# A change to a kernel

A Trainium2 kernel in raw Bass. Each change is traced through the code before it is run; then its result is given, and at the end why.

## The inputs

From the reference program:

~~~python
kernel_name = 'mk_vit_tower_d1_tok_img4096_r4_70a930'
~~~

The reference program's inputs, by name, type and shape:

~~~text
x: float32 [16, 128, 64, 2]
L0_tok_log_dt: float32 [128]
L0_tok_B: float32 [128, 64, 2]
L0_tok_inv_A_real: float32 [128, 64]
L0_tok_A_imag: float32 [128, 64]
L0_attn_Wq: float32 [1024, 1024]
L0_attn_bq: float32 [1024]
L0_attn_Wk: float32 [1024, 1024]
L0_attn_bk: float32 [1024]
L0_attn_Wv: float32 [1024, 1024]
L0_attn_bv: float32 [1024]
L0_attn_Wo: float32 [1024, 1024]
L0_attn_bo: float32 [1024]
L0_ffn_gate_q: int32 [2752, 1024]
L0_ffn_gate_scale: float32 [2752]
L0_ffn_gate_A: float32 [1024, 32]
L0_ffn_gate_B: float32 [32, 2752]
L0_ffn_up_q: int32 [2752, 1024]
L0_ffn_up_scale: float32 [2752]
L0_ffn_up_A: float32 [1024, 32]
L0_ffn_up_B: float32 [32, 2752]
L0_ffn_down_q: int32 [1024, 2752]
L0_ffn_down_scale: float32 [1024]
L0_ffn_down_A: float32 [2752, 32]
L0_ffn_down_B: float32 [32, 1024]
~~~

## The kernel

This version passes the check below. Parts that the changes do not touch are left out, as marked.

~~~python
import math
from contextlib import ExitStack
import concourse.bass as bass
from concourse import mybir
F32 = mybir.dt.float32
F32R = mybir.dt.float32r
F16 = mybir.dt.float16
BF16 = mybir.dt.bfloat16
I32 = mybir.dt.int32
ALU = mybir.AluOpType
ACT = mybir.ActivationFunctionType
X = mybir.AxisListType.X
# ... lines 13 to 456 left out
                normalised(dve, u - 2)
                nc.vector.reciprocal(rs[u % 2][:, 0:1], std[u % 2][:]).then_inc(s_rs, 1)
            def normalise(u):
                dve.wait_ge(s_rs, u + 1)
                ts(nrm[u % 2], tok[u % 2][:], minus_mean[u % 2][:], rs[u % 2][:, 0:1], ALU.add, ALU.mult).then_inc(s_nrd, 1)
            def low(u, tiles=slice(0, KT), done=0):
                dve.wait_ge(s_hi, u + 1 + done)
                tt(xn_lo[:, tiles, :].rearrange("p k (c h) -> p k c h", h=H)[:, :, :, channels(u)],
                   pn[:, tiles, :].rearrange("p k (c h) -> p k c h", h=UH),
                   xn_hi[:, tiles, :].rearrange("p k (c h) -> p k c h", h=H)[:, :, :, channels(u)], ALU.subtract).then_inc(s_lo, 1)
            slices(0)
            for k in range(-1, UNITS + 3):
                if each(-1, k):
                    second_factor(k + 1)
                    made = second_power(k + 1, 0)
                if each(2, k):
                    inverse(k - 2)
                    if k - 2 in by_dve:
                        normalise(k - 2)
                if each(-1, k):
                    power(k + 1, 0, made)
                if k == UNITS:
                    mean(k - 1)
                if each(3, k):
                    if k - 3 < UNITS - 1:
                        low(k - 3)
                    else:
                        first.low(nc, dve, 0, 1)
                        for part in two:
                            low(k - 3, slice(part * KT // 2, (part + 1) * KT // 2), part)
                if each(-1, k):
                    made = second_power(k + 1, 1)
                if k in (-1, 0):
                    tables(1, k + 1)
                if each(-2, k):
                    slices(k + 2)
                if 7 <= k < 11:
                    first.find_big_quarter(nc, dve, chain, 0, k - 7)
                if k == UNITS - 3:
                    first.find_scale(nc, dve, chain, 0)
                if each(-1, k):
                    power(k + 1, 1, made)
                if each(1, k) and k < UNITS:
                    mean(k - 1)
                if k == UNITS - 1:
                    first.low(nc, dve, 0, 0)
    return sems
HEADS, HD = 32, 32
HPT = P // HD
CH = 512
NCH = TOK // CH
BPC = CH // H
W_TOP = 2.0 ** 4
V_TOP = 2.0 ** -1
P_TOP = 2.0 ** 5
VG = 2
VGROUPS = KT // VG
VW = VG * P
VPAIRS = C // 2
STEPS = KT * NCH
V_LEAD = 3
V_STEPS = VGROUPS * VPAIRS - V_LEAD
R = 32
I = 2752
IT = -(-I // P)
FULL = I // P
REST = I - FULL * P
HB = FULL * 2 * P + P
Q_ZERO, Q_STEP, LR_SCALE = 7.5, 0.005, 0.02
PAIRS = NCH // 2
BPP = C // PAIRS
KH = KT // 2
JOBS = [(0, 0), (1, 0), (FULL, 0), (FULL, 1)] + [(i, 0) for i in range(2, FULL)] + [(i, 1) for i in range(FULL)]
KINDS = ["half" if i == FULL else "whole" if g < 2 else "seven" for g, (i, _) in enumerate(JOBS)]
SEVENS = 4
SECOND = SEVENS + FULL - 2
TWICE = (6, 12, 18)
KD = 10
# ... lines 535 to 541 stand in the diff
    def __init__(self, half, whole, seven):
        self.value, self.ends, count = {}, [], 0
        for g, kind in enumerate(KINDS):
            for name in {"half": half, "whole": whole, "seven": seven}[kind]:
                count += 1
                self.value[g, name] = count
            self.ends.append(count)
        self.total = count
    def __call__(self, g, name):
        return self.value[g, name]
    def end(self, g):
        return self.ends[g]
PROD = Events(("a", "b"), ("gate_a", "up_a", "gate_b", "up_b"), ("p1", "p6", "p5", "p2", "p7", "p3", "p4"))
READ = Events(("gate_a", "up_a", "gate_b", "up_b"), ("gate_a", "up_a", "gate_b", "up_b"),
              ("w1", "v", "w3", "x5", "w2", "gate_a", "x7", "gate_b", "up_a"))
LOWS = Events(("a", "b"), ("gate_a", "up_a", "gate_b", "up_b"), ("gate_a", "gate_b", "up_b", "up_a"))
TERM = Events(("a", "b"), ("gate_a", "up_a", "gate_b", "up_b"), ("gate_a",))
SNAP = Events((), (), ("gate", "up"))
class Rooms:
    def __init__(self, nc):
        self.nc, self.base = nc, -(-nc.sbuf_base // 32) * 32
        at, self.start = self.base, {}
        for name, size in (("x_hi", 32768), ("x_lo", 32768), ("w", 16384), ("wv", 16384), ("raw_v", 8192), ("raw", 8192),
                           ("v2", 16384), ("v1", 16384), ("bob", 4096), ("v0", 16384), ("prob", 16384), ("probt", 8192),
                           ("qk", 4096), ("ot", 4096), ("extra", 8192), ("small", 3936)):
            self.start[name] = at
            at += size
        self.end = at
        assert at <= nc.sbuf_usable_end, at
    def put(self, name, shape, dt, room, skip=0):
        return self.nc.alloc_sbuf_tensor_at(name, shape, dt, offset=self.start[room] + skip)
    def filler(self, room, until, skip=0):
        at, end = self.start[room] + skip, self.start[until] if until else self.end
        def take(name, shape, dt=F32):
            nonlocal at
            size = math.prod(shape[1:]) * (2 if dt == F16 else 4)
            here, at = at, at + -(-size // 32) * 32
            assert at <= end, (name, at, end)
            return self.nc.alloc_sbuf_tensor_at(name, shape, dt, offset=here)
        return take
class First:
    def __init__(self, nc, rooms, small):
        self.w = rooms.put("w_qk", [P, 2, 2, 2, D], F16, "w")
        self.wv = rooms.put("w_v", [P, 2, 2, KT * VW], F16, "wv")
        self.raw, self.raw_v = rooms.put("w_raw", [P, 2, D], F32, "raw"), rooms.put("wv_raw", [P, KT * VW], F32, "raw_v")
        self.all_v = small("wv_all", [P, P])
        self.big_v, self.low_v, self.scale_v = (small("wv_" + n, [P, 1]) for n in ("big", "pow", "scale"))
        self.back_v, self.quarters = small("wv_back", [P, VGROUPS]), small("wv_quarters", [P, 4])
        self.bias, self.top, self.put_v = small("b_qkv", [P, 3, KT]), small("b_top", [P, 3, KT]), small("bv_scaled", [P, KT])
        self.big_dram = nc.dram_tensor("wv_bigs", (VGROUPS, P), F32, kind="Internal").ap()
        self.s_bias, self.s_raw, self.s_raw_v, self.s_big_v, self.s_put_v, self.s_all_v, self.s_scale_v, self.s_hi_v, self.s_lo_v = (
            nc.alloc_semaphore("w_" + n)
            for n in ("bias", "raw", "raw_v", "big_v", "put_v", "all_v", "scale_v", "hi_v", "lo_v"))
    def exchange(self, sp, g):
        sp.wait_ge(self.s_big_v, g + 1)
        sp.dma_start(self.big_dram[g:g + 1, :].rearrange("o p -> p o"), self.big_v[:]).then_inc(self.s_put_v, 16)
        sp.wait_ge(self.s_put_v, 16 * (g + 1))
        sp.dma_start(self.all_v[:], self.big_dram[g:g + 1, :].broadcast_to([P, P])).then_inc(self.s_all_v, 16)
    def find_tops(self, nc, dve, chain):
        dve.wait_ge(self.s_bias, 16)
        chain.after(nc.vector.scalar_tensor_tensor(self.top[:], self.bias[:], -1.0, self.bias[:], ALU.mult, ALU.max))
        chain.mark(nc.vector.tensor_scalar(self.top[:, 0:2, :], self.top[:, 0:2, :], 1.0 / HD, None, ALU.mult))
        chain.after(nc.vector.tensor_scalar(self.top[:, 2, :], self.top[:, 2, :], 1.0 / 512, None, ALU.mult))
    def find_big(self, nc, dve, chain, g):
        dve.wait_ge(self.s_raw_v, 16 * (g + 1))
        chain.after(nc.vector.tensor_reduce(self.big_v[:], self.raw_v[:], X, ALU.max, apply_absolute_value=True))
        nc.vector.scalar_tensor_tensor(self.big_v[:], self.big_v[:], self.top[:, 2, 2 * g:2 * g + 1], self.top[:, 2, 2 * g + 1:2 * g + 2],
                                       ALU.max, ALU.max).then_inc(self.s_big_v, 1)
    def find_big_quarter(self, nc, dve, chain, g, q):
        cols = slice(q * KT * VW // 4, (q + 1) * KT * VW // 4)
        if q == 0:
            dve.wait_ge(self.s_raw_v, 16 * (g + 1))
        chain.after(nc.vector.tensor_reduce(self.quarters[:, q:q + 1], self.raw_v[:, cols], X, ALU.max, apply_absolute_value=True))
        if q == 3:
            chain.after(nc.vector.tensor_reduce(self.big_v[:], self.quarters[:], X, ALU.max))
            nc.vector.scalar_tensor_tensor(self.big_v[:], self.big_v[:], self.top[:, 2, 2 * g:2 * g + 1], self.top[:, 2, 2 * g + 1:2 * g + 2],
                                           ALU.max, ALU.max).then_inc(self.s_big_v, 1)
    def find_scale(self, nc, dve, chain, g):
# ... lines 620 to 642 left out
def layer(nc, t, out, first, rooms, small, xn_hi, xn_lo, ident, mask, h0_dram):
# ... lines 644 to 711 left out
    dsum = [[put(f"hid_sum{k}{part}", [P, KD, P], F16, room, at + 2560 * part) for part in two]
            for k, (room, at) in enumerate((("probt", 0), ("w", 11008), ("v0", 11008), ("v1", 11008)))]
    f1 = put("hid_f1", [P, KD, P], F32, "probt", 5120)
    f3 = put("hid_f3", [P, KD, P], F32, "wv", 40960)
# ... lines 716 to 731 left out
    with ExitStack() as st:
        st.enter_context(nc.psum_tensor("acc_and_low_room", [P, 5, CH], F32))
        f2_room = st.enter_context(nc.psum_tensor("hid_f2", [P, 3 * CH], F32))
        f2 = f2_room[:, 0:KD * P].rearrange("p (k t) -> p k t", t=P)
# ... lines 736 to 758 left out
    s_dprod, s_dread, s_dfirst, s_half = (sem("f_" + n) for n in ("dprod", "dread", "dfirst", "half"))
# ... lines 760 to 762 left out
    s_l1, s_l2, s_l3, s_l4 = (sem(f"f_level_sum{n}") for n in (1, 2, 3, 4))
# ... lines 764 to 779 left out
    def dprod(q, name):
        return len(DOWN_PROD) * (q - PLAIN_PAIRS) + DOWN_PROD.index(name) + 1
    def dread(q, name):
        return len(DOWN_READ) * (q - PLAIN_PAIRS) + DOWN_READ.index(name) + 1
    def hid_part(n, k, part):
        return parts[n % 4][:, 0:FULL * 2 * P].rearrange("p (i a t) -> p i a t", a=2, t=P)[:, k, part, :]
    def hid_half(n, k, part):
        return parts[n % 4][:, 0:FULL * 2 * P].rearrange("p (i a t) -> p i a t", a=2, t=P)[:, KD * k:KD * (k + 1), part, :]
    def hid_piece(n, k, h, part):
        return piece(hid_half(n, k, part), h)
    def level_block(k, b, i):
        return levels[KD * k + i][:, b * CH:(b + 1) * CH]
    def level_sum(n, i):
        if n == 2:
            return level_block(0, 1, i)
        at = (1, 3, 4).index(n) * KD + i
        return (x2_hi, x2_lo)[at // 16][:, at // 2 % KT, D + at % 2 * CH:D + (at % 2 + 1) * CH]
    def piece(room, h):
        return room[:, KD // 2 * h:KD // 2 * (h + 1), :]
# ... lines 799 to 805 left out
    def _(sp):
# ... lines 807 to 987 left out
        for q in range(DP):
            next_residual(2 * q)
            if q + 2 < DP:
                if q >= PLAIN_PAIRS:
# ... lines 992 to 995 left out
                if q >= PLAIN_PAIRS:
# ... lines 997 to 1010 left out
    def _(pool):
# ... lines 1012 to 1027 left out
        tt = nc.gpsimd.tensor_tensor
# ... lines 1029 to 1052 left out
            gate1, gate2, up1, up2 = (q16[LOADS[g] % 2][:, m, at * KH * P:(at + 1) * KH * P] for m in two for at in two)
            sum1, sum2, sum3, sum4 = (qsum[g % 2][:, k, :] for k in four)
            pool.wait_ge(s_q, LOADS[g] + 1)
            pool.wait_ge(s_prod, PROD.end(g - 2))
            chain.after(tt(sum1, up1, up2, ALU.add))
            chain.after(tt(sum2, sum1, gate1, ALU.subtract))
            chain.mark(tt(sum3, gate1, up1, ALU.subtract))
            tt(sum4, gate2, sum2, ALU.subtract).then_inc(s_qsum, 1)
        def low_hidden(g, c):
            pool.wait_ge(s_hhi, 2 * g + 2 - c)
            hi, lo = hid_at(g, c)
            tt(lo, us[g % 2][c][:].rearrange("p (n t) -> p n t", t=H), hi, ALU.subtract).then_inc(s_hlo, 1)
        def convert_levels(i):
            pool.wait_ge(s_lraw, 16 * (i + 1))
            nc.gpsimd.tensor_scalar(levels[i], levels_raw[:], Q_ZERO, None, ALU.subtract).then_inc(s_lev, 1)
        for n in range(2, C):
            residual(n)
            if n in (10, 11):
                pool.wait_ge(s_adlo, 1)
                pool.wait_ge(s_xlo, BPP)
                if n == 11:
                    pool.wait_ge(s_blo, 4)
                sum_one(0, 2 * n - 20)
                sum_one(0, 2 * n - 19)
            if n in (12, 13):
                sum_three(0, 2 * n - 24)
                sum_three(0, 2 * n - 23)
        level = 0
        for g in range(NJ):
            pool.wait_ge(s_xlo, C)
            if g > SEVENS:
                low_hidden(g - 1, 1)
                low_hidden(g - 1, 0)
            if SEVENS <= g + 1 < NJ:
                level_sums(g + 1)
            if g == 1:
                for k in range(KH):
                    low_four(0, k)
            if SEVENS <= g < SEVENS + 4 * KH:
                p, k = sum_at(g)
                if (g - SEVENS) % 4 == 0:
                    sum_one(p, k)
                    sum_three(p, k)
                if (g - SEVENS) % 4 == 2:
                    low_two(p, k)
                if (g - SEVENS) % 4 == 3:
                    low_four(p, k)
            if g > SECOND:
                for _ in range(2 if g - SECOND in TWICE else 1):
                    if level < IT:
                        convert_levels(level)
                        level += 1
        low_hidden(NJ - 1, 1)
        low_hidden(NJ - 1, 0)
        def residual_and_term(n):
            pool.wait_ge(s_h1d, 16 * (n + 1))
            pool.wait_ge(s_lrt, 2 * n + 2)
            tt(lrt[n % 2][:], lrt[n % 2][:], h1d[:], ALU.add).then_inc(s_sum, 1)
        def hid_one(q, h):
            pool.wait_ge(s_parts[(2 * q + 1) % 4], 16 * ((2 * q + 1) // 4 + 1))
            if q > PLAIN_PAIRS:
                pool.wait_ge(s_dl[0], q - PLAIN_PAIRS)
                pool.wait_ge(s_f2, q - PLAIN_PAIRS)
            to = piece(f1, h)
            chain.after(tt(to, hid_piece(2 * q + 1, 0, h, 0), hid_piece(2 * q + 1, 1, h, 0), ALU.add))
            chain.after(tt(to, to, hid_piece(2 * q + 1, 0, h, 1), ALU.add))
            tt(to, to, hid_piece(2 * q + 1, 1, h, 1), ALU.add).then_inc(s_f1, 1)
        def hid_three(q, h):
            pool.wait_ge(s_parts[2 * q % 4], 16 * (2 * q // 4 + 1))
            if q > PLAIN_PAIRS:
                pool.wait_ge(s_dl[2], q - PLAIN_PAIRS)
            to = piece(f3, h)
            chain.after(tt(to, hid_piece(2 * q, 0, h, 0), hid_piece(2 * q + 1, 0, h, 0), ALU.subtract))
            chain.after(tt(to, to, hid_piece(2 * q, 0, h, 1), ALU.add))
            tt(to, to, hid_piece(2 * q + 1, 0, h, 1), ALU.subtract).then_inc(s_f3, 1)
        pool.wait_ge(s_prod, PROD.total)
        for i in range(KD):
            tt(level_sum(3, i), level_block(1, 1, i), level_block(0, 1, i), ALU.subtract).then_inc(s_l3, 1)
        for q in range(DP):
            sums = PLAIN_PAIRS <= q + 1 < DP
            if sums:
                hid_one(q + 1, 0)
                hid_one(q + 1, 1)
            residual_and_term(2 * q)
            if sums:
                hid_three(q + 1, 0)
                hid_three(q + 1, 1)
            residual_and_term(2 * q + 1)
    @block.tensor
    def _(pe):
        def products(t, m, start, end):
            n, j, c = place(t, m), t // NCH, t % NCH
            tok = slice(c * CH, (c + 1) * CH)
            out = ps_p[n % 2]
            for k in range(start, end):
                at = slice(k * P, (k + 1) * P)
                nc.tensor.matmul(out[:], w[:, j % 2, m, 0, at], xn_hi[:, k, tok], start=(k == 0), stop=False)
                nc.tensor.matmul(out[:], w[:, j % 2, m, 0, at], xn_lo[:, k, tok], start=False, stop=False)
                last = nc.tensor.matmul(out[:], w[:, j % 2, m, 1, at], xn_hi[:, k, tok], start=False, stop=(k == KT - 1))
            if end == KT:
                last.then_inc(s_proj, 1)
        def enter(n):
            if n >= 2:
                pe.wait_ge(s_lo, n - 1)
        def value_tile(n, g, tile):
            tok = slice(tile * P, (tile + 1) * P)
            out = ps_p[n % 2][:, (tile % 2) * VW:(tile % 2 + 1) * VW]
            for k in range(KT):
                at = slice(k * VW, (k + 1) * VW)
                nc.tensor.matmul(out, xn_hi[:, k, tok], wv[:, g % 2, 0, at], start=(k == 0), stop=False)
                nc.tensor.matmul(out, xn_hi[:, k, tok], wv[:, g % 2, 1, at], start=False, stop=False)
                last = nc.tensor.matmul(out, xn_lo[:, k, tok], wv[:, g % 2, 0, at], start=False, stop=(k == KT - 1))
            if tile % 2:
                last.then_inc(s_proj, 1)
        def transposes(t, a):
            pe.wait_ge(s_prob[a // 2], t + 1)
            if t or a:
                pe.wait_ge(s_ptl, 4 * t + a)
            for b in range(BPC):
                last = nc.tensor.transpose(ps_t[:, b * H:(b + 1) * H], prob[t % 2][a // 2][:, a % 2 * BPC + b, :], ident[:])
            last.then_inc(s_tr, 1)
        def values(t):
            g, col = (t // NCH) // VG, (t // NCH) % VG * P
            pe.wait_ge(s_ptl, 4 * t + 4)
            pe.wait_ge(s_lo, of_pair(VPAIRS * g + 2 * (t % NCH) + 1) + 1)
            if t:
                pe.wait_ge(s_ol, t)
            for b in four:
                tile = (t % NCH) * BPC + b
                q = slice(b * H, (b + 1) * H)
                for of_v, of_p in ((vh, pth), (vh, ptl), (vl, pth)):
                    for a in range(HPT):
                        r = slice(HD * a, HD * a + HD)
                        last = nc.tensor.matmul(ps_o[r, q], of_v[g % 2][:, tile, col + HD * a:col + HD * a + HD],
                                                of_p[a][:, q],
                                                start=(of_v is vh and of_p is pth), stop=(of_v is vl))
            last.then_inc(s_val, 1)
        def scores(t):
            pe.wait_ge(s_lo, place(t, 1) + 1)
            if t:
                pe.wait_ge(s_mask[1], t)
            for b in four:
                at = slice(b * H, (b + 1) * H)
                for of_q, of_k in ((qh, kh), (qh, kl), (ql, kh)):
                    for a in range(HPT):
                        r = slice(HD * a, HD * a + HD)
                        last = nc.tensor.matmul(ps_s[:, a, at], of_q[r, at], of_k[r, at],
                                                start=(of_q is qh and of_k is kh), stop=(of_q is ql))
            last.then_inc(s_score, 1)
        pe.wait_ge(first.s_lo_v, 2)
        for n in range(V_LEAD):
            enter(n)
            value_tile(n, 0, 2 * n)
            value_tile(n, 0, 2 * n + 1)
        for s in range(STEPS):
            j, mixed = s // NCH, s <= V_STEPS
            pe.wait_ge(s_wlo, 2 * j + 1)
            enter(place(s, 0))
            products(s, 0, 0, KT // 2)
            if s >= 2:
                transposes(s - 2, 3 if mixed else 1)
            products(s, 0, KT // 2, KT)
            if s >= 2:
                if mixed:
# ... lines 1217 to 1483 left out
        for n in range(1, 2 * PLAIN_PAIRS):
            last = down(n, 0, KD)
            if n == 2 * PLAIN_PAIRS - 1:
                last.then_inc(s_half, 1)
            low_term(n, 0)
            down(n, KD, 16)
            low_term(n, 1)
            down(n, 16, IT).then_inc(s_main, 1)
        def down_block(bank, of_hid, of_levels, adds, ends):
            for i in range(KD):
                for part in two:
                    last = nc.tensor.matmul(banks[bank], of_hid(i, part), of_levels(i), start=(not adds and i == 0 and part == 0),
                                            stop=(ends and i == KD - 1 and part == 1), skip_group_check=adds)
            return last
        def down_rest(bank, n, b, adds):
            for i in range(2 * KD, IT):
                for part in two if i < FULL else (0,):
                    at = slice((2 * i + part) * P, (2 * i + part + 1) * P)
                    last = nc.tensor.matmul(banks[bank], parts[n % 4][:, at], levels[i][:, b * CH:(b + 1) * CH],
                                            start=(not adds and i == 2 * KD and part == 0), stop=(i == FULL), skip_group_check=adds)
            return last
        for q in range(PLAIN_PAIRS, DP):
            r = q - PLAIN_PAIRS + 1
# ... lines 1507 to 1512 left out
            down_block(0, lambda i, part: hid_part(n, i, part), lambda i: level_block(0, 0, i), False, True).then_inc(s_dprod, 1)
# ... lines 1514 to 1521 left out
            down_block(0, lambda i, part: hid_part(n, KD + i, part), lambda i: level_block(1, 0, i), True, False)
# ... lines 1523 to 1525 left out
            if r == 1:
                pe.wait_ge(s_l2, KD)
            else:
                pe.wait_ge(s_dread, dread(q - 1, "c21"))
            down_block(1, lambda i, part: dsum[1][part][:, i, :], lambda i: level_sum(2, i), False, True).then_inc(s_dprod, 1)
            pe.wait_ge(s_dl[0], r)
            if r == 1:
                pe.wait_ge(s_l1, KD)
            else:
                pe.wait_ge(s_dread, dread(q - 1, "c12"))
            down_block(2, lambda i, part: dsum[0][part][:, i, :], lambda i: level_sum(1, i), False, True).then_inc(s_dprod, 1)
            pe.wait_ge(s_dl[2], r)
            if r == 1:
                pe.wait_ge(s_l3, KD)
            pe.wait_ge(s_dread, dread(q, "v"))
            down_block(1, lambda i, part: dsum[2][part][:, i, :], lambda i: level_sum(3, i), True, True).then_inc(s_dprod, 1)
# ... lines 1542 to 1544 left out
            down_block(2, lambda i, part: dsum[3][part][:, i, :], lambda i: level_block(1, 1, i), True, False)
            down_rest(2, n, 1, True).then_inc(s_dprod, 1)
            low_term(m, 1)
            if r == 1:
                pe.wait_ge(s_l4, KD)
            pe.wait_ge(s_dread, dread(q, "x7"))
            down_block(1, lambda i, part: hid_part(m, KD + i, part), lambda i: level_sum(4, i), True, False)
            down_rest(1, m, 0, True).then_inc(s_dprod, 1)
    @block.scalar
    def _(act):
# ... lines 1555 to 1757 left out
                convert(2)
            if g == SEVENS - 1:
                act.wait_ge(s_prod, PROD.end(2))
                for k in range(KH):
                    high_sum(0, k, e2[0][k][:], x2_hi[:, k, chunk(0, 1)], s_t2h, s_e2)
            if kind == "whole":
                term(g, 0, 0, 0)
                term(g, 1, 0, 1)
                if g == 0:
                    for k in range(KH):
                        high_sum(0, k, e3[0][k][:], t3[0][0][:, k, :], s_t3h, s_e3)
                    high_low(VPAIRS - 1)
            elif kind == "half":
                term_half(g, 0)
            else:
                term(g, 0, 0, 0)
            if g:
                gate(g - 1, 1)
            if kind == "seven":
                first_product(g)
            if g:
                high_hidden(g - 1, 1)
                high_hidden(g - 1, 0)
            if g == 2:
                convert(SEVENS)
            if SEVENS <= g < NJ - 1:
                convert(g + 1)
            if kind == "whole":
                term(g, 0, 1, 0)
                term(g, 1, 1, 1)
            elif kind == "half":
                term_half(g, 1)
            if g == 1:
                for k in range(KH):
                    high_sum(0, k, e4[0][k][:], t4[0][0][:, k, :], s_t4h, s_e4)
            if SEVENS <= g < SEVENS + 4 * KH:
                p, k = sum_at(g)
                if (g - SEVENS) % 4 == 1:
                    high_sum(p, k, e1[p][k][:], t1[p][0][:, k, :], s_t1h, s_e1)
                    high_sum(p, k, e3[p][k][:], t3[p][0][:, k, :], s_t3h, s_e3)
                if (g - SEVENS) % 4 == 2:
                    high_sum(p, k, e2[p][k][:], x2_hi[:, k, chunk(p, 1)], s_t2h, s_e2)
                if (g - SEVENS) % 4 == 3:
                    high_sum(p, k, e4[p][k][:], t4[p][0][:, k, :], s_t4h, s_e4)
            if g == SECOND + 1:
                inner_parts(0)
                inner_parts(1)
            gate(g, 0)
        gate(NJ - 1, 1)
        high_hidden(NJ - 1, 1)
        high_hidden(NJ - 1, 0)
        act.wait_ge(s_hlo, 2 * NJ)
        def down_term(n, b):
            act.wait_ge(s_dlr, 2 * n + b + 1)
            if n >= 2:
                act.wait_ge(s_y, n - 1)
            nc.scalar.activation(lrt[n % 2][:, b * CH:(b + 1) * CH], ps_l[:, 0, :], ACT.Copy, scale=down_back[:]).then_inc(s_lrt, 1)
        inner_parts(2)
        inner_parts(3)
        def high_hid_sum(q, k, src, made, each):
            r = q - PLAIN_PAIRS
            act.wait_ge(made, each * (r + 1))
            if r:
                act.wait_ge(s_dprod, dprod(q - 1, ("p5", "p6", "p7", "p3")[k]))
            nc.scalar.activation(dsum[k][0][:], src, ACT.Copy).then_inc(s_dh[k], 1)
        def first_down(q):
            act.wait_ge(s_dprod, dprod(q, "p1"))
            if q > PLAIN_PAIRS:
                act.wait_ge(s_dread, dread(q - 1, "c21"))
            nc.scalar.activation(first_d[:], acc[0][:, 0, :], ACT.Copy).then_inc(s_dfirst, 1)
        act.wait_ge(s_prod, PROD.total)
        for q in range(DP):
            sums = PLAIN_PAIRS <= q + 1 < DP
            if q >= PLAIN_PAIRS:
                high_hid_sum(q, 2, f3[:], s_f3, 2)
                first_down(q)
            down_term(2 * q, 0)
            if q >= PLAIN_PAIRS:
                high_hid_sum(q, 3, f2, s_f4, 1)
            down_term(2 * q, 1)
            if sums:
                high_hid_sum(q + 1, 0, f1[:], s_f1, 2)
                high_hid_sum(q + 1, 1, f2, s_f2, 1)
            down_term(2 * q + 1, 0)
            down_term(2 * q + 1, 1)
    @block.vector
    def _(dve):
        chain = Chain(dve, s_dve)
        tt, ts, stt = nc.vector.tensor_tensor, nc.vector.tensor_scalar, nc.vector.scalar_tensor_tensor
        reduce = nc.vector.tensor_reduce
        def find_big(j):
            dve.wait_ge(first.s_raw, 16 * (j + 1))
            chain.after(reduce(big[:], raw[:], X, ALU.max, apply_absolute_value=True))
            tt(big[:], big[:], first.top[:, 0:2, j], ALU.max).then_inc(s_big, 1)
        def find_scales(j):
            dve.wait_ge(s_all, 16 * (j + 1))
            chain.after(reduce(low2[:], every[:].rearrange("p q m -> p m q"), X, ALU.max))
            power_of_two(chain, low2[:], scale[:], W_TOP)
            chain.after(ts(back[:], low2[:], 1.0 / W_TOP, None, ALU.mult))
            chain.after(stt(score_scale[:, j:j + 1], back[:, 0:1], HD ** -0.5, back[:, 1:2], ALU.mult, ALU.mult))
            tt(put_bias[:, :, j], bias[:, 0:2, j], scale[:], ALU.mult).then_inc(s_scale, 1)
        def low_weights(j, m):
            dve.wait_ge(s_whi, 2 * j + m + 1)
            stt(w[:, j % 2, m, 1, :], raw[:, m, :], scale[:, m:m + 1], w[:, j % 2, m, 0, :], ALU.mult, ALU.subtract).then_inc(s_wlo, 1)
        def low(t, m, out, high):
            n = place(t, m)
            dve.wait_ge(s_hi, n + 1)
            stt(out[:], ps_p[n % 2][:], put_bias[:, m, t // NCH:t // NCH + 1], high[:], ALU.add, ALU.subtract).then_inc(s_lo, 1)
        def low_values(n, g, pair):
            dve.wait_ge(s_hi, n + 1)
            tt(vl[g % 2][:, 2 * pair:2 * pair + 2, :].rearrange("p b f -> p (b f)"), ps_p[n % 2][:],
               vh[g % 2][:, 2 * pair:2 * pair + 2, :].rearrange("p b f -> p (b f)"), ALU.subtract).then_inc(s_lo, 1)
        def masked(t, p):
            j = t // NCH
            if p == 0:
                dve.wait_ge(s_score, t + 1)
            if t >= 2:
                dve.wait_ge(s_tr, 4 * (t - 2) + 2 * p + 2)
            stt(prob[t % 2][p][:], ps_s[:, 2 * p:2 * p + 2, :].rearrange("p a (b k) -> p (a b) k", k=H), score_scale[:, j:j + 1],
                bc(mask[:], 2 * BPC, 1), ALU.mult, ALU.add).then_inc(s_mask[p], 1)
        def top(t, p):
            dve.wait_ge(s_mask[p], t + 1)
            if t:
                dve.wait_ge(s_sub[p], t)
            reduce(mx[p][:], prob[t % 2][p][:], X, ALU.max).then_inc(s_max[p], 1)
        def sums(t, p):
            dve.wait_ge(s_exp[p], t + 1)
            if t:
                dve.wait_ge(s_prob[p], t)
            chain.after(reduce(sm[p][:], prob[t % 2][p][:], X, ALU.add))
            nc.vector.reciprocal(sm[p][:], sm[p][:]).then_inc(s_rc[p], 1)
        def low_prob(t, a):
            dve.wait_ge(s_pth, 4 * t + a + 1)
            stt(ptl[a][:], ps_t[:], P_TOP, pth[a][:], ALU.mult, ALU.subtract).then_inc(s_ptl, 1)
        def low_output(t):
            dve.wait_ge(s_ox, t + 1)
            stt(ot[t % 2][:, :, 1, :], ps_o[:].rearrange("p (n t) -> p n t", t=H), first.put_v[:, t // NCH:t // NCH + 1],
                ot[t % 2][:, :, 0, :], ALU.add, ALU.subtract).then_inc(s_ol, 1)
        def statistics(q):
            dve.wait_ge(s_job, 16 * (2 * q + 2) if q < 2 else 64 + 16 * (q - 1))
            if q == 0:
                reduce(stat[:, 5:6], raw_v[:, D:D + IT * R], X, ALU.max, apply_absolute_value=True).then_inc(s_stat, 1)
            elif q == 1:
                chain.mark(reduce(stat[:, 3:5], raw_v[:, IT * 2 * R:IT * 2 * (R + 1)].rearrange("p (m i) -> p m i", m=2), X, ALU.max,
                                  apply_absolute_value=True))
                chain.after(reduce(tmp44[:], raw_v[:, 0:IT * 2 * R].rearrange("p (k r) -> p k r", r=R), X, ALU.add,
                                   apply_absolute_value=True))
                reduce(stat[:, 1:3], tmp44[:].rearrange("p (i m) -> p m i", m=2), X, ALU.max).then_inc(s_stat, 1)
            else:
                reduce(stat[:, 4 + q:5 + q], raw_v[:], X, ALU.max, apply_absolute_value=True).then_inc(s_stat, 1)
        def output_scales():
            dve.wait_ge(s_lim, 16)
            chain.after(reduce(lim[:], raw_v[:, 0:10 * P].rearrange("p (q m) -> p m q", m=10), X, ALU.max))
            chain.after(tt(wo_four[:], lim[:, 6:10], first.back_v[:], ALU.mult))
            chain.after(reduce(wo_low[:], wo_four[:], X, ALU.max))
            power_of_two(chain, wo_low[:], wo_top[:], W_TOP)
            chain.mark(ts(wo_back[:], wo_low[:], 1.0 / W_TOP, None, ALU.mult))
            ts(wo_scale[:], first.back_v[:], wo_top[:], None, ALU.mult).then_inc(s_wscale, 1)
        def low_output_weights(g, k):
            dve.wait_ge(s_woh, 2 * g + k + 1)
            stt(wol[:, 2 * g + k, :], raw_v[:, k * D:(k + 1) * D], wo_scale[:, g:g + 1], woh[:, 2 * g + k, :],
                ALU.mult, ALU.subtract).then_inc(s_wol, 1)
        def factors():
            dve.wait_ge(s_norm, 1)
            chain.mark(nc.vector.tensor_copy(pows[:, 0:1], a_norm[:]))
# ... lines 1923 to 2197 left out
                first_and_low(g, "w3", 1, 1, 0)
                add_product(g, "x5", "p5", "w3", 2, 1, 1)
                first_and_low(g, "w2", 1, 0, 1)
                dve.wait_ge(s_term, TERM(g, "gate_a"))
                add_product(g, "gate_a", "p2", "w1", 0, 0, 0)
                add_product(g, "x7", "p7", "x5", 1 + 2 * (g % 2), 1, 1)
                if SEVENS <= g < SEVENS + 4 * KH:
                    p, k = sum_at(g)
                    if (g - SEVENS) % 4 == 1:
                        low_one(p, k)
                        sum_two(p, k)
                    if (g - SEVENS) % 4 == 2:
                        low_three(p, k)
                        sum_four(p, k)
                if g == SECOND + 3:
                    dve.wait_ge(s_bdraw, 16)
                    for k, group in ((0, 1), (1, 3)):
                        r = slice(R * group, R * group + R)
                        chain.after(nc.vector.tensor_copy(bd[k][:], bd_raw[:]))
                        last = tt(bd[k][r, :], bd_raw[r, :], bd[k][r, :].bitcast(F32), ALU.subtract)
                        if k == 0:
                            chain.mark(last)
                    last.then_inc(s_bd, 1)
                if g == SECOND + 2:
                    inner_low(0)
                    inner_low(1)
                add_product(g, "gate_b", "p3", "v", 2, 0, 1)
        add_product(NJ - 1, "up_a", "p4", "w2", 1 + 2 * ((NJ - 1) % 2), 1, 0)
        hidden(NJ - 1, 1)
        hidden(NJ - 1, 0)
        def scale_sums(n):
            dve.wait_ge(s_main, n + 1)
            if n > 1:
                dve.wait_ge(s_yout[n % 2], 16 * (n // 2))
            tt(y[n % 2][:], acc[n % 2][:].rearrange("p b n -> p (b n)"), scl_d[:], ALU.mult).then_inc(s_y1, 1)
        def add_first(n):
            dve.wait_ge(s_y1, n + 1)
            dve.wait_ge(s_sum, n + 1)
            tt(y[n % 2][:], y[n % 2][:], lrt[n % 2][:], ALU.add).then_inc(s_y, 1)
        def low_hid_sum(q, k, src):
            dve.wait_ge(s_dh[k], q - PLAIN_PAIRS + 1)
            tt(dsum[k][1][:], src, dsum[k][0][:], ALU.subtract).then_inc(s_dl[k], 1)
        def sum_two_hid(q):
            r = q - PLAIN_PAIRS
            dve.wait_ge(s_f1, 2 * r + 2)
            dve.wait_ge(s_parts[2 * q % 4], 16 * (2 * q // 4 + 1))
            if r:
                dve.wait_ge(s_dl[3], r)
            chain.after(tt(f2, f1[:], hid_half(2 * q, 0, 0), ALU.subtract))
        def sum_two_low(q):
            tt(f2, f2, hid_half(2 * q, 0, 1), ALU.subtract).then_inc(s_f2, 1)
        def sum_four_hid(q):
            dve.wait_ge(s_dl[1], q - PLAIN_PAIRS + 1)
            chain.after(tt(f2, hid_half(2 * q, 1, 0), f2, ALU.subtract))
            tt(f2, f2, hid_half(2 * q, 1, 1), ALU.add).then_inc(s_f4, 1)
        def sum_down(q, name, product, bank, to, other, behind):
            dve.wait_ge(s_dprod, dprod(q, product))
            if behind:
                dve.wait_ge(s_dread, dread(q, behind))
            tt(to, banks[bank], other, ALU.add).then_inc(s_dread, 1)
        left, right = slice(0, CH), slice(CH, D)
        def scaled(to, cols):
            chain.mark(tt(to[:, cols], to[:, cols], scl_d[:, cols], ALU.mult))
        def add_term(n, cols):
            chain.wait()
            dve.wait_ge(s_sum, n + 1)
            tt(y[n % 2][:, cols], y[n % 2][:, cols], lrt[n % 2][:, cols], ALU.add).then_inc(s_y, 1)
        def last_down(q):
            sum_down(q, "c21", "p4", 1, y[1][:, left], first_d[:], None)
            dve.wait_ge(s_dread, dread(q, "c21"))
            scaled(y[1], left)
        inner_low(2)
        inner_low(3)
        dve.wait_ge(s_prod, PROD.total)
        for i in range(KD):
            tt(level_sum(1, i), level_block(0, 1, i), level_block(0, 0, i), ALU.subtract).then_inc(s_l1, 1)
        dve.wait_ge(s_dscl, 16)
        ts(scl_d[:], scl_d[:], down_scale[:], None, ALU.mult).then_inc(s_dscl2, 1)
        dve.wait_ge(s_low, LOWS.total)
        dve.wait_ge(s_dscl2, 1)
        for n in range(2):
            scale_sums(n)
            add_first(n)
        sum_two_hid(PLAIN_PAIRS)
        sum_two_low(PLAIN_PAIRS)
        low_hid_sum(PLAIN_PAIRS, 0, f1[:])
        low_hid_sum(PLAIN_PAIRS, 1, f2)
        scale_sums(2)
        add_first(2)
        dve.wait_ge(s_half, 1)
        for i in range(KD):
            dve.wait_ge(s_l3, i + 1)
            tt(level_sum(2, i), level_sum(3, i), level_block(0, 0, i), ALU.add).then_inc(s_l2, 1)
        scale_sums(3)
        for i in range(KD):
            dve.wait_ge(s_l2, i + 1)
            tt(level_sum(4, i), level_block(1, 0, i), level_sum(2, i), ALU.subtract).then_inc(s_l4, 1)
        add_first(3)
        for q in range(PLAIN_PAIRS, DP):
            if q > PLAIN_PAIRS:
                last_down(q - 1)
                add_term(2 * q - 1, slice(0, D))
            low_hid_sum(q, 2, f3[:])
            sum_four_hid(q)
            dve.wait_ge(s_yout[0], 16 * q)
            dve.wait_ge(s_dprod, dprod(q, "p2"))
            tt(y[0][:, left], banks[0], scl_d[:, left], ALU.mult).then_inc(s_dread, 1)
            dve.wait_ge(s_dfirst, q - PLAIN_PAIRS + 1)
            dve.wait_ge(s_yout[1], 16 * q)
            sum_down(q, "x22", "p22", 3, y[1][:, right], first_d[:], None)
            low_hid_sum(q, 3, f2)
            sum_down(q, "v", "p6", 1, y[0][:, right], first_d[:], None)
            if q + 1 < DP:
                sum_two_hid(q + 1)
            sum_down(q, "x5", "p5", 2, y[1][:, right], y[1][:, right], "x22")
            if q + 1 < DP:
                sum_two_low(q + 1)
            sum_down(q, "x7", "p7", 1, y[1][:, right], y[1][:, right], "x5")
            if q + 1 < DP:
                low_hid_sum(q + 1, 0, f1[:])
                low_hid_sum(q + 1, 1, f2)
            dve.wait_ge(s_dread, dread(q, "x7"))
            scaled(y[1], right)
            sum_down(q, "c12", "p3", 2, y[0][:, right], y[0][:, right], "v")
            dve.wait_ge(s_dread, dread(q, "c12"))
            scaled(y[0], right)
            add_term(2 * q, slice(0, D))
        add_term(C - 1, right)
        last_down(DP - 1)
        add_term(C - 1, left)
    block_stack.close()
def vit_tower(nc, t, out):
    h0_dram = nc.dram_tensor("h0_tokens", (C, H, D), F32, kind="Internal").ap()
    rooms = Rooms(nc)
    small = rooms.filler("small", None)
    ident, mask = small("ident", [P, P]), small("causal_mask", [P, P])
    s_const = nc.alloc_semaphore("const_loaded")
    first = First(nc, rooms, small)
    x_hi, x_lo = rooms.put("x_hi", [P, KT, TOK], F16, "x_hi"), rooms.put("x_lo", [P, KT, TOK], F16, "x_lo")
    with nc.Block() as block:
        @block.sync
        def _(sp):
            sp.dma_start(ident[:], t["ident"]).then_inc(s_const, 16)
            sp.dma_start(mask[:], t["mask"]).then_inc(s_const, 16)
            sp.wait_ge(s_const, 32)
    nc.clear_and_free_semaphores(ssm_and_norm(nc, t["ssm"], t["c_re"], t["c_im"], h0_dram, x_hi, x_lo, ident,
                                              t["w_qk"][0, :, :, :], t["w_v"][0, :, :], t["b_qkv"], first, rooms))
    nc.all_engine_barrier()
    layer(nc, t, out, first, rooms, small, x_hi, x_lo, ident, mask, h0_dram)
def layouts(v):
    import numpy as np
    def padded(a, axis):
        room = list(a.shape)
        room[axis] = IT * P - a.shape[axis]
        return np.concatenate([a, np.zeros(room, a.dtype)], axis)
    def twice(a):
        return np.concatenate([a, a], 0)
    f = {n: np.asarray(a) for n, a in v.items()}
    x, b = f["x"], f["L0_tok_B"]
    def half_last(a, b):
        full = FULL * P
        both = np.stack([padded(a, 0), padded(b, 0)])
        both[0, full:] = both[1, full:] = np.concatenate([a[full:], b[full:]])
        return both
    def twice_last(a):
        return np.concatenate([a, a[FULL * P:]], 0)
    q_gu = half_last(f["L0_ffn_gate_q"], f["L0_ffn_up_q"])
    s_gu = half_last(f["L0_ffn_gate_scale"], f["L0_ffn_up_scale"])
    b_gu = np.stack([f["L0_ffn_gate_B"], f["L0_ffn_up_B"]])
    bt_gu = np.stack([padded(f["L0_ffn_gate_B"].T, 0), padded(f["L0_ffn_up_B"].T, 0)])
    wqk = np.stack([f["L0_attn_Wq"], f["L0_attn_Wk"]])
    bqkv = np.stack([f["L0_attn_bq"], f["L0_attn_bk"], f["L0_attn_bv"]])
    a_gu = np.concatenate([f["L0_ffn_gate_A"], f["L0_ffn_up_A"]], 1)
    at = np.arange(P)
    out = {
        "ssm": np.stack([np.broadcast_to(f["L0_tok_log_dt"], (P, H)), twice(f["L0_tok_inv_A_real"].T),
                         twice(f["L0_tok_A_imag"].T), twice(b[..., 0].T), twice(b[..., 1].T)], 1),
        "c_re": twice(x[..., 0].transpose(2, 1, 0)),
# ... lines 2376 to 2407 left out
~~~

## The check

Each version is built for the chip and then run in the instruction-level simulator with its race detector on. The run must end, and the outputs must be finite and agree with the reference within bounds. A version can fail by a data race, a semaphore race, a deadlock, NaN or inf, wrong values, a read of memory that it has not written, or a refusal by the build. The simulator fills memory that was never written with NaN and refuses most reads of bytes that still belong to an earlier tile. The race detector takes semaphore waits and drains, with what follows from them, as order. Queue order serves between TensorE's matmuls and transposes, except in the row-tile case below; on another engine it does not order a compute instruction's write after an earlier compute instruction's read, whatever the distance. It also counts as data races, when nothing orders them, two engines on one PSUM bank and 32-partition quadrant, reads included; two matmuls from different row tiles of one tiling mode into one bank and quadrant; and two Pool instructions in which different Q7 cores both read or both write the same 16 partitions, the cores being counted from each operand's start partition. A wait on an engine's compute instruction covers its earlier compute instructions. Most reads of SBUF or PSUM bytes last written under another tensor's name are refused, padding included.

## Change 1, to the kernel above

~~~diff
--- before.py
+++ after.py
@@ -535,7 +535,7 @@
 DP = C // 2
 DOWN_PROD = ("p1", "p22", "p2", "p6", "p5", "p7", "p3", "p4")
 DOWN_READ = ("c11", "x22", "v", "x5", "x7", "c12", "c21")
-PLAIN_PAIRS = 2
+PLAIN_PAIRS = 1
 NJ = len(JOBS)
 LOADS = [g if g < SEVENS - 1 else g - 1 for g in range(NJ)]
 class Events:
~~~

### Trace

1. The only hunk sets `PLAIN_PAIRS` from 2 to 1. It changes:
   - the indices of `dprod`/`dread` (base `q - PLAIN_PAIRS`);
   - the `sums` conditions on Pool and ACT;
   - PE's `range(1, 2 * PLAIN_PAIRS)`, and so the counts of `s_main` and `s_half`;
   - PE's and DVE's `range(PLAIN_PAIRS, DP)`;
   - DVE's `sum_two_hid(PLAIN_PAIRS)` group;
   - SP's `q >= PLAIN_PAIRS` branches.

   Buffers whose first use moves one pair earlier include `f1`, `f3`, `f2` (PSUM), `dsum` and `first_d`; PE's first reads of the level sums in `x2_hi`/`x2_lo` move too. No shape changes.

2. PE count of `s_main`. The loop `for n in range(1, 2 * PLAIN_PAIRS)` ran n = 1, 2, 3 and now runs n = 1 only. Each trip ends in `down(n, 16, IT).then_inc(s_main, 1)`. Block n = 0 lies in lines left out; since `scale_sums(3)` waits for 4 in the passing version, that block gives one. The total is now 2. `s_half` still fires, because n == 1 meets `n == 2 * PLAIN_PAIRS - 1`. After that, the loop from q = 1 counts in `s_dprod` in the printed lines.

3. DVE consumer. The calls are literal and do not follow the constant: `for n in range(2)`, then `scale_sums(2)`, `add_first(2)`, `scale_sums(3)`, `add_first(3)`. `scale_sums(2)` begins with `dve.wait_ge(s_main, n + 1)`, a wait for 3. Only 2 arrive. Could PE's q = 1 iteration supply a third? The printed products all increment `s_dprod`; lines 1507 to 1525 are partly left out, but an increment there would already have been in the passing kernel for q ≥ 2. Even so, PE at r == 1 waits `s_l2, KD`, and `s_l2` is produced on DVE only after `scale_sums(2)`. On the printed lines this wait is never met.

4. Does DVE even reach `scale_sums(2)`? First the ACT loop, q = 0: `sums = PLAIN_PAIRS <= q + 1 < DP` is now 1 <= 1, true, where it was false. ACT therefore issues:
   - `down_term(0, 0)` and `down_term(0, 1)`, which take `s_lrt` to 2;
   - `high_hid_sum(1, 0, f1[:], s_f1, 2)`;
   - `high_hid_sum(1, 1, f2, s_f2, 1)`, which waits `s_f2 >= 1`;
   - only then `down_term(1, 0)` and `down_term(1, 1)`, which take `s_lrt` to 3 and 4.

5. Pool loop, q = 0: `hid_one(1, 0)` and `hid_one(1, 1)` give `s_f1` = 2, with r = 0 so no `s_dl` wait. `residual_and_term(0)` waits `s_lrt >= 2`, met, and makes `s_sum` = 1. `hid_three(1, ·)` follows. Then `residual_and_term(1)` waits `s_lrt >= 4`, which needs ACT's `down_term(1, 1)`.

6. DVE: `scale_sums(0)`, `add_first(0)` (`s_sum >= 1`, met), `scale_sums(1)`, then `add_first(1)` waits `s_sum >= 2`. That second increment is the one in `residual_and_term(1)`. `sum_two_low(1)`, the producer of `s_f2`, comes after `add_first(1)` in DVE's stream. So ACT waits on `s_f2` from DVE, DVE on `s_sum` from Pool, and Pool on `s_lrt` from ACT: a closed cycle. This corrects step 3 in one point: DVE stops at `add_first(1)`, before it reaches `scale_sums(2)`.

7. Does the old order avoid this cycle for a visible reason? With the value 2, `sums` first holds at q = 1. ACT then needs `s_f2` after `down_term(2, ·)`, while DVE has only `add_first(1)` ahead of `sum_two_hid(2)`; that asks `s_sum >= 2`, given by the q = 0 trip with no Strassen sums. `add_first(2)` stands after the `f2` group. The literal placement fits 2 and not 1, so the cycle is new.

8. Could a race be met first? Moved writes before the stop:
   - `f1`, `f3` by Pool, behind `s_prod >= PROD.total` and the loads on `s_parts`;
   - `dsum[0][0]` by ACT, behind the same `PROD.total` and `s_f1 >= 2`.

   `f1` lies at probt + 5120 and `dsum[0]` at probt + 0 with 5120 bytes for two parts, so these two do not overlap. Which earlier names in those rooms may still have readers is decided in left-out lines. `f2` is never written, since DVE stops earlier. The in-place `level_sum(2)` over `level_block(0,1)` is not reached either.

9. SP at q = 0 takes the branch below `PLAIN_PAIRS` as before; its details are left out. No SP increment on `s_f2`, `s_sum` or `s_lrt` is printed, so nothing there opens the cycle.

10. Weighing: the three-engine cycle of steps 4 to 6 holds on every schedule, and the missing third `s_main` stands behind it. A race through a reused room before that point is only possible. No new operand is illegal and no space grows. The forecast is a hang.

Verdict before the run: it deadlocks (chance of passing: 2 in 100).

### Result

The version deadlocked.

~~~text
DeadlockException: Deadlock detected!
simulate(): machine quiescent with 12 timeline(s) still parked — deadlock:
  Core 0: DVE waits for PE, PE waits for ACT, ACT waits for DVE.
  Core 0: DVE is stuck at I-23360 (TensorTensor, kernel.py:2232): f_main (Sem250) is 1 and must be >= 2. PE I-16333 (Matmult, kernel.py:1464) would add 1, but comes 23 instructions after I-16310, where PE is stuck.
  Core 0: PE is stuck at I-16310 (EventSemaphore, just before kernel.py:1474): f_lrt (Sem252) is 2 and must be >= 3. ACT I-19730 (Activation, kernel.py:1814) would add 1, but comes 1 instruction after I-19728, where ACT is stuck; 29 more instructions would add to it.
  Core 0: ACT is stuck at I-19728 (Activation, kernel.py:1822): f_f2 (Sem230) is 0 and must be >= 1. DVE I-23368 (TensorTensor, kernel.py:2248) would add 1, but comes 5 instructions after I-23360, where DVE 
~~~

## Trying a fix

Steps 6 and 7 found the misplaced `f2` group. In the cut message DVE stops earlier, at `f_main` 1 of 2; PE needs `f_lrt` 3, ACT `f_f2` 1. The repair ties the whole literal order to `PLAIN_PAIRS`, which also removes step 3's wait for `s_main` 3.

~~~diff
--- before.py
+++ after.py
@@ -2276,5 +2276,5 @@
         dve.wait_ge(s_low, LOWS.total)
         dve.wait_ge(s_dscl2, 1)
-        for n in range(2):
+        for n in range(2 * PLAIN_PAIRS - 2):
             scale_sums(n)
             add_first(n)
@@ -2283,15 +2283,15 @@
         low_hid_sum(PLAIN_PAIRS, 0, f1[:])
         low_hid_sum(PLAIN_PAIRS, 1, f2)
-        scale_sums(2)
-        add_first(2)
+        scale_sums(2 * PLAIN_PAIRS - 2)
+        add_first(2 * PLAIN_PAIRS - 2)
         dve.wait_ge(s_half, 1)
         for i in range(KD):
             dve.wait_ge(s_l3, i + 1)
             tt(level_sum(2, i), level_sum(3, i), level_block(0, 0, i), ALU.add).then_inc(s_l2, 1)
-        scale_sums(3)
+        scale_sums(2 * PLAIN_PAIRS - 1)
         for i in range(KD):
             dve.wait_ge(s_l2, i + 1)
             tt(level_sum(4, i), level_block(1, 0, i), level_sum(2, i), ALU.subtract).then_inc(s_l4, 1)
-        add_first(3)
+        add_first(2 * PLAIN_PAIRS - 1)
         for q in range(PLAIN_PAIRS, DP):
             if q > PLAIN_PAIRS:
~~~

DVE now makes `f2` before `scale_sums(0)`, so ACT can reach `down_term(1, 0)` and PE can finish block 1. The plain blocks are then exactly 0 and 1, matching `s_main`. The risk is in left-out lines: a literal count in PE's first Strassen wait or in SP, or a late reader of the rooms of `f1`, `f3` and `dsum`, now written a pair earlier. A pass is somewhat more likely than not. Chance of passing: 62 in 100.

The patched version passed the check.

The run confirms that the build, the waits and the values hold with `PLAIN_PAIRS` at 1; the patched version was not run on a chip. The patch cures the fault and keeps the change. In DVE's stream `scale_sums(0)` now stands behind the `f2` group, and so behind Pool's `hid_one` and ACT's sums. Another repair, which was not run, would move both of ACT's `down_term(2 * q + 1, ·)` calls before the sums and still drop the calls for blocks 2 and 3. Moving only the first would leave the Pool cycle of steps 4 to 6, because `residual_and_term(1)` needs `s_lrt` 4. The removal of the calls for blocks 2 and 3 was not tested alone, so the run does not prove it separately.

## Why change 1 failed

The deciding rule, from message and code: each engine's stream stays behind its unmet wait, so an increment issued behind that wait cannot release it. With the value 2, `sums` was false at q = 0, and both `down_term(1, ·)` calls came without a wait for `s_f2`.

A chip would hang too: the Trainium skill's page on debugging hangs lists unsatisfiable semaphore waits as a cause.

The trace in hindsight. Step 4 decided it, finding ACT's wait on `s_f2` ahead of `down_term(1, 0)`. Step 6 is false in "DVE stops at `add_first(1)`": it stops one call earlier, at `scale_sums(1)`, and the reported cycle runs through PE, not Pool. Its Pool cycle is sound in the code but lies behind that stop. Step 10 is false in the same way where it says that this cycle holds on every schedule: DVE never reaches its wait on `s_sum` for 2. Its forecast of a hang holds. Step 7 is false in "only `add_first(1)` ahead": `scale_sums(1)` also precedes the `f2` group, and it needs the second `s_main`. Step 1 is false in saying that the count of `s_half` changes: it stays 1, and only its place moves, from n = 3 to n = 1. Step 2 inferred one `s_main` from the left-out n = 0 block; the reported value confirms it. Step 3's missing third `s_main` is a real second fault in the code, which no run reached; the patched version no longer makes those calls. PE's wait on `s_lrt` is in left-out lines. The early writes that step 8 left open met no race in the patched version.

To carry over. When a constant that sets where a pipelined phase begins is changed, check every literal call beside it, and for each engine that now waits earlier, which increments stand behind that wait and who needs them.
